# A change to a kernel

A Trainium2 kernel in Tile. Each change is traced through the code before it is run; then its result is given, and at the end why.

## The inputs

From the reference program:

~~~python
kernel_name = 'mk_adaln_ffn_d2_seqx_r4_59dd1c'
~~~

The reference program's inputs, by name, type and shape:

~~~text
x: float32 [8, 256, 512]
itok_Bx257_0_4111: int32 [8, 257]
itok_B_37_3939: int32 [8]
itok_B_0_6: int32 [8]
L0_cond_Wq: float32 [512, 512]
L0_cond_Wk: float32 [256, 512]
L0_cond_Wv: float32 [256, 512]
L0_cond_Wo: float32 [512, 512]
L0_cond_q_norm_scale: float32 [64]
L0_cond_k_norm_scale: float32 [64]
L0_cond_k_blocks: float32 [4112, 4, 16, 64]
L0_cond_v_blocks: float32 [4112, 4, 16, 64]
L0_ffn_gate_w: float32 [8, 512]
L0_ffn_W: float32 [512, 512]
L0_ffn_atoms: float32 [64, 4096]
L0_ffn_expert_atom_weights: float32 [8, 64]
L0_ffn_importance: float32 [8, 4096]
L0_ffn_mask_idx: int32 [4096]
L1_cond_W: float32 [512, 512]
L1_cond_A: float32 [8, 16, 512]
L1_cond_Bm: float32 [8, 512, 16]
L1_cond_scalings: float32 [8]
L1_ffn_gate_w: float32 [512, 8]
L1_ffn_fc1_w: float32 [8, 512, 512]
L1_ffn_fc1_b: float32 [8, 512]
L1_ffn_fc2_w: float32 [8, 512, 512]
L1_ffn_fc2_b: float32 [8, 512]
L1_ffn_alpha: float32 [8]
~~~

## The kernel

This version passes the check below. Parts that the changes do not touch are left out, as marked.

~~~python
from contextlib import ExitStack
import concourse.bass as bass
import concourse.tile as tile
from concourse import mybir
from concourse.masks import make_identity
from concourse._compat import with_exitstack
F32 = mybir.dt.float32
I32 = mybir.dt.int32
AF = mybir.ActivationFunctionType
ALU = mybir.AluOpType
AX = mybir.AxisListType
PSUM = bass.MemoryType.PSUM
DRAM = bass.MemoryType.DRAM
P = 128
B, T, D = 8, 256, 512
N = B * T
NT = N // P
NTB = N // 512
KC = D // P
H, G, HD = 8, 4, 64
HALF = HD // 2
# ... lines 22 to 25 left out
E = 8
HR = P // 2
# ... lines 28 to 30 left out
NSQ = NSC // 4
# ... lines 32 to 41 left out
class Plan:
    PAIRED, FULL = 128 * HR, 256 * HR
    def __init__(self, full, side, tiles):
        self.full = list(range(E)) + [e for e in range(E) for _ in range(full[e] - 1)]
        self.side = [e for e in range(E) for _ in range(side[e])]
        self.tiles = tiles
        self.F, self.D = len(self.full), len(self.side)
        self.n = self.F + self.D
        self.by_expert = []
        for e in range(E):
            t = P + HR * side[e]
            u = t + P * (full[e] - 1)
            early = self.FULL + P * e
            second = self.PAIRED + HR * (self.F + sum(side[:e])) - P
            whole = self.FULL + P * (E + sum(full[:e]) - e) - t
            first = HR * self.F - u
            self.by_expert.append((t, u, early + 1, second - early, whole - second, first - whole))
# ... lines 59 to 61 left out
def two_layer_kernel(ctx: ExitStack, tc: tile.TileContext, io: dict, out: bass.AP):
    nc = tc.nc
    ctx.enter_context(nc.allow_non_contiguous_dma(reason="small index, scale and bias loads"))
    const = ctx.enter_context(tc.tile_pool(name="const", bufs=1))
    dram = ctx.enter_context(tc.tile_pool(name="dram", bufs=1, space=DRAM))
    kv_new = dram.tile([N, 2 * G * HD], F32, name="kv_new")
# ... lines 68 to 71 left out
    ident = const.tile([P, P], F32, name="ident")
    make_identity(nc, ident)
    lg0 = const.tile([P, NT, E], F32, name="lg0")
    RK, BW = 16, 32
    aTg = const.tile([P, KC, B, BW], F32, name="aTg")
    GB = const.tile([P, B // 4, D], F32, name="GB")
    def in_a_row(products, late=False):
        for j, product in enumerate(products):
            if j == 0:
                first = product()
                if late:
                    tc.keep_in_program_order(first)
# ... lines 84 to 100 stand in the diff
        for d in range(KC):
            nc.tensor.transpose(pt[:, d, :], parts[:, d * P : (d + 1) * P], ident)
        nc.vector.tensor_reduce(
            dst,
            pt.rearrange("p d (o c) -> p d c o", o=KC)[:, :, :E, :],
            AX.X,
            ALU.add,
        )
    def routing_constants(pool, plan=None, late=False, quads=False):
        after = tc.keep_in_program_order if late else lambda ins: ins
# ... lines 111 to 139 left out
        if plan:
            fixed_i = pool.tile([P, 6, E], I32, name="fixed_i")
            for j, values in enumerate(zip(*plan.by_expert)):
# ... lines 143 to 174 left out
        part = pool.tile([P, 1], F32, name="part")
        after(nc.vector.tensor_copy(part, part_i))
# ... lines 177 to 180 left out
        return earlier, ahead, same_e, below_e, count, tok, part, fixed, ones
    def ranks(*args):
        return finished(ranks_in_parts(*args))
    def ranks_in_parts(pool, psum, consts, sel, tags=("route_a", "route_b")):
# ... lines 185 to 188 left out
        pst = psum.tile([n, P], F32, name="pst", tag=tags[0])
        nc.tensor.transpose(pst, flat_sel, ident)
# ... lines 191 to 226 left out
        at = pool.tile(each, F32, name="at")
# ... lines 228 to 252 left out
    def fill_slots(keep, pool, psum, tag, consts, slot, rem, cf, n, at_once, quads, ways=1, hots=None):
        count, tok, part = consts[4:7]
# ... lines 255 to 264 left out
        wide = P // ways if ways > 1 else 2 * n
# ... lines 266 to 326 left out
        if ways > 1:
            parts = pool.tile([P, P], F32, name="parts")
# ... lines 329 to 349 left out
    def route_early(keep, pool, psum, consts, sel, coef, tag, hots):
# ... lines 351 to 353 left out
        _, prk = yield from ranks_in_parts(pool, psum, consts, sel, ("misc", "misc"))
# ... lines 355 to 374 left out
        slot = pool.tile([P, 2 * nt], F32, name="slot")
# ... lines 376 to 381 left out
    def route(keep, pool, psum, consts, plan, sel, coef, tag, beside=None, skip=0, quads=False):
# ... lines 383 to 431 left out
        slot = pool.tile(both, F32, name="slot")
# ... lines 433 to 450 left out
        filled = finished(
# ... lines 452 to 474 left out
        at = pool.tile(each, F32, name="at")
# ... lines 476 to 511 left out
        slot = pool.tile([P, 2 * NT], F32, name="slot")
# ... lines 513 to 542 left out
    def shifted_exp(pool, val, ex):
        each = list(val.shape)
        mx = pool.tile(each[:2], F32, name="mx")
# ... lines 546 to 550 left out
    def normalized(pool, val):
        each = list(val.shape)
        sm = pool.tile(each[:2], F32, name="sm")
# ... lines 554 to 578 left out
    def columns(lists, s):
        first, have = [(f, have) for f, have in lists if f <= s][-1]
# ... lines 581 to 592 left out
    def multiplied(py, xT, weights, experts):
# ... lines 594 to 603 left out
        in_a_row(
# ... lines 605 to 614 left out
    def transposed(dst, src):
        for k in range(KC):
            nc.tensor.transpose(dst[:, k, :], src[:, k * P : (k + 1) * P], ident)
    def turned(pool, psum, xs, copy=nc.vector.tensor_copy):
        pa = psum.tile([P, KC, P], F32, name="pa")
        transposed(pa, xs)
        xsT = pool.tile([P, KC, P], F32, name="xsT")
        copy(xsT, pa)
# ... lines 623 to 640 left out
    op = ost.enter_context(tc.tile_pool(name="op", bufs=1, side="right"))
    woT = op.tile([P, KC, D], F32, name="woT")
    gwo = op.tile([P, KC, BW], F32, name="gwo")
    nc.gpsimd.memset(gwo, 0.0)
    oTs = {}
    def load_delta(half, pool, engines, bufs, tag="raw", paced=False, cuts=1):
        dsrc = delta_d[: D * D, :].rearrange("(c p r) e -> c p r e", p=P, r=D)
        QD = D // 4
        places = [(k, slice(j * QD, (j + 1) * QD)) for k in range(HK) for j in range(4)]
        raws = []
        def read():
            k, cols = places[len(raws)]
            raw = pool.tile([P, QD, E], F32, name="raw", tag=tag, bufs=bufs)
            nc.sync.dma_start(raw, dsrc[half * HK + k][:, cols, :])
            raws.append(raw)
        for _ in range(bufs):
            read()
        for n, (k, cols) in enumerate(places):
            for part in range(cuts):
                yield
                step = QD // cuts
                first = cols.start + part * step
                copy = engines[n % len(engines)](
                    delta[half][:, k, :, first : first + step],
                    raws[n][:, part * step : (part + 1) * step, :].rearrange("p r e -> p e r"),
                )
                if paced:
                    tc.keep_in_program_order(copy)
# ... lines 669 to 676 left out
    def output_rows(i, psum, pool, tag="misc"):
        ph = psum.tile([P, D], F32, name="ph", tag=tag)
        for k in range(KC):
            nc.tensor.matmul(
                ph,
                oTs[i // 2][:, k, (i % 2) * P : (i % 2 + 1) * P],
# ... lines 683 to 685 left out
            )
            if k == KC // 2 - 1:
                yield
        h = pool.tile([P, D], F32, name="h", bufs=2)
        nc.scalar.copy(h, ph)
# ... lines 691 to 697 stand in the diff
        idxp = att.enter_context(tc.tile_pool(name="idxp", bufs=2))
        qtp = att.enter_context(tc.tile_pool(name="qtp", bufs=3))
        kvp = [att.enter_context(tc.tile_pool(name="kvp0", bufs=1))]
        place_ap = att.enter_context(tc.tile_pool(name="place_ap", bufs=1))
        put_i = place_ap.tile([P, NSC], I32, name="put_i")
# ... lines 703 to 706 left out
        dp = proj.enter_context(tc.tile_pool(name="dp", bufs=1))
        wkv = dp.tile([P, KC, 512], F32, name="wkv")
        blocks = [
            dp.tile([P, KC, 512], F32, name=f"xb{j}", tag="xb", bufs=2) for j in range(NTB + 1)
# ... lines 711 to 713 left out
        gw = ap.tile([P, KC, BW], F32, name="gw")
# ... lines 715 to 718 left out
        eaw = dp.tile([E, 2, ATOMS], F32, name="eaw")
        nc.scalar.dma_start(eaw[:, 0, :], io["eaw"])
        nc.sync.dma_start(blocks[0], xsrc[:, :, :512])
        kv_i = ap.tile([P, B], I32, name="kv_i")
        nc.sync.dma_start(kv_i, io["kv_lens"].partition_broadcast(P))
        inv = dp.tile([P, HALF], F32, name="inv")
        nc.sync.dma_start(inv, io["inv_freq"].partition_broadcast(P))
        gains = {}
        for src in ("k_scale", "q_scale"):
            gains[src] = dp.tile([P, HD], F32, name=f"gain_{src}")
# ... lines 729 to 731 left out
        nc.sync.dma_start(blocks[1], xsrc[:, :, 512:1024])
        imp = dp.tile([P, NSC, E], F32, name="imp")
# ... lines 734 to 737 left out
        mcol_i = dp.tile([P, NSC], I32, name="mcol_i")
# ... lines 739 to 743 left out
        for j in range(2):
            atoms.append(dp.tile([P, P, NSQ], F32, name=f"atoms{j}", tag="spread", bufs=2))
# ... lines 746 to 753 left out
        for j in range(2, NTB + 1):
            cols = slice(j % NTB * 512, (j % NTB + 1) * 512)
            nc.sync.dma_start(blocks[j], xsrc[:, :, cols])
# ... lines 757 to 759 left out
        emx = dp.tile([E, 1], F32, name="emx")
        nc.vector.tensor_reduce(emx, share, AX.X, ALU.max, negate=True)
        esm = dp.tile([E, 1], F32, name="esm")
        nc.scalar.activation(share, share, AF.Exp, bias=emx, accum_out=esm)
        nc.vector.reciprocal(esm, esm)
        nc.vector.tensor_scalar(share, share, esm, None, ALU.mult)
        nc.vector.tensor_copy(eaw[:, 1, :], share)
        kcos = dp.tile([P, NT, HD], F32, name="kcos")
        ksin = dp.tile([P, NT, HD], F32, name="ksin")
        qcos = ap.tile([P, NT, HD], F32, name="qcos")
        qsin = ap.tile([P, NT, HD], F32, name="qsin")
        lo_, hi_ = slice(0, HALF), slice(HALF, HD)
        rot = ExitStack()
        wp = rot.enter_context(tc.tile_pool(name="wp", bufs=1, side="right"))
# ... lines 774 to 822 left out
        WU = 3 * P
# ... lines 824 to 858 left out
        NCOL = B // 2
# ... lines 860 to 869 left out
        part = ap.tile([P, 3], F32, name="part")
        nc.vector.tensor_copy(part, part_i)
        odd = part[:, 2:3]
        def of_partition(name, by_batch):
            pairs = by_batch.rearrange("p (c o) -> p o c", o=2)
            dst = ap.tile([P, NCOL], F32, name=name)
# ... lines 876 to 894 left out
        slots = WIN // BLOCK
# ... lines 896 to 922 left out
        held = ap.tile([P, NCOL], F32, name="held")
# ... lines 924 to 930 left out
        far = dp.tile([P, WIN], F32, name="far")
        nc.vector.tensor_copy(far, far_i)
        slot_at = ap.tile([P, 1], F32, name="slot_at")
        nc.vector.tensor_scalar(slot_at, part[:, 0:1], float(BLOCK), None, ALU.mult)
        nc.vector.tensor_scalar(far, far, slot_at, None, ALU.subtract)
        near = []
        for col in range(NCOL):
            n = dp.tile([P, WIN], F32, name=f"near{col}")
# ... lines 939 to 943 left out
            near.append(n)
        def find_blocks(psum, rs):
# ... lines 946 to 950 left out
            nc.vector.tensor_tensor(
                each,
                held[:, :, None, None].to_broadcast(full),
                ident.rearrange("p (o q) -> p o q", o=2)[:, None, :, 32 : 32 + NCAND]
# ... lines 955 to 957 left out
            pc = psum.tile([P, NCB], F32, name="pc", tag="psd")
# ... lines 959 to 965 left out
            nc.scalar.copy(cand, pc)
# ... lines 967 to 973 left out
            pb = psum.tile([P, NCOL, 2, 4], F32, name="pb", tag="psd")
# ... lines 975 to 983 left out
            for o in range(2):
                nc.scalar.copy(
# ... lines 986 to 988 left out
        j_i = dp.tile([P, B, NCAND], I32, name="j_i")
# ... lines 990 to 1010 left out
        code_i = dp.tile([P, B, NCAND], I32, name="code_i")
# ... lines 1012 to 1016 left out
        nc.vector.tensor_tensor(code0, code0, tbase, ALU.add)
        tbase_r = tbase.rearrange("p b j -> p (b j)")
        code_r = code0.rearrange("p b j -> p (b j)")
        idx_old = ap.tile([P, B, NCK], I32, name="idx_old")
        idx_new = ap.tile([P, B, NCK], I32, name="idx_new")
# ... lines 1022 to 1028 stand in the diff
            nc.vector.tensor_scalar(t, t, 0.5, None, ALU.is_lt)
            which = idxp.tile([P, NCB], F32, name="which")
            nc.vector.scalar_tensor_tensor(
                which, code_r, offb, t, ALU.add, ALU.mult
            )
# ... lines 1034 to 1046 left out
            nc.vector.tensor_scalar(idx_old[:, b, :], old, offb, None, ALU.add)
# ... lines 1048 to 1050 left out
        def gather_old(b):
            r = b % 3
            kv_rows[b] = [
                kvp[r // 2].tile([P, 2 * G * HD], F32, name=f"kv{r}", bufs=NCK)
# ... lines 1055 to 1069 left out
        def squares(src, heads, pool):
            sq = pool.tile([P, heads, HD], F32, name="sq")
# ... lines 1072 to 1075 left out
        def rotated(i, heads, src, ctab, stab, dst, pool):
            full = [P, heads, HD]
            half = [P, heads, HALF]
            xb = pool.tile(full, F32, name="xrot")
            for dst_h, src_h in ((lo_, hi_), (hi_, lo_)):
                nc.vector.tensor_tensor(
                    xb[:, :, dst_h],
                    src[:, :, src_h],
                    stab[:, i, None, dst_h].to_broadcast(half),
                    ALU.mult,
                )
            nc.vector.tensor_tensor(
                dst, src, ctab[:, i, None, :].to_broadcast(full), ALU.mult
            )
            nc.vector.tensor_tensor(dst, dst, xb, ALU.add)
        def query_parts(i, xcols, psum, tag, pool, early=False):
            pq = psum.tile([P, H * HD], F32, name="pq", tag=tag)
# ... lines 1093 to 1098 left out
            q3 = pq.rearrange("p (h d) -> p h d", d=HD)
            qr = pool.tile([P, H, HD], F32, name="qr")
            rotated(i, H, q3, qcos, qsin, qr, pool)
            ms = squares(q3, H, pool)
            by, eps = 1.0 / (HD * SCALE * SCALE), epss[:, 1:2]
            if early:
                nc.scalar.activation(ms, ms, AF.Sqrt, bias=eps, scale=by)
                nc.vector.reciprocal(roots[:, i, :], ms)
# ... lines 1107 to 1114 left out
        def queries_turned(qrs, psum, tag):
            QT = qtp.tile([P, KC, T], F32, name="QT")
            for t, qr in enumerate(qrs):
# ... lines 1118 to 1137 left out
        with proj:
            qp = proj.enter_context(tc.tile_pool(name="qp", bufs=3))
            psq = proj.enter_context(tc.tile_pool(name="psq", bufs=3, space=PSUM))
            dw = proj.enter_context(tc.tile_pool(name="dw", bufs=3))
            psd = proj.enter_context(tc.tile_pool(name="psd", bufs=3, space=PSUM))
            def keys_values(i):
                xb = blocks[i // 4]
# ... lines 1145 to 1166 left out
            QD = D // 4
            w0s = {}
            def load_base(c, part):
                cols = slice(part * QD, (part + 1) * QD)
                w0s[c, part] = dw.tile([P, QD], F32, name="w0", bufs=4)
                nc.sync.dma_start(w0s[c, part], io["w0T"][c * P : (c + 1) * P, cols])
            def spread_base(c, part):
                cols = slice(part * QD, (part + 1) * QD)
                w0 = w0s.pop((c, part))
                spread = dp.tile([P, QD, E], F32, name="spread", bufs=2)
# ... lines 1177 to 1198 left out
            pw = [
# ... lines 1200 to 1230 left out
            place = dp.tile([P, NSC], F32, name="place")
# ... lines 1232 to 1235 left out
            aside_i = dp.tile([P, NSC], I32, name="aside_i")
            nc.gpsimd.iota(aside_i, pattern=[[0, NSC]], base=D * D, channel_multiplier=1)
            aside = dp.tile([P, NSC], F32, name="aside")
            nc.vector.tensor_copy(aside, aside_i)
            nc.vector.tensor_tensor(aside, aside, place, ALU.subtract)
            below = dp.tile([P, P], F32, name="below")
# ... lines 1242 to 1251 left out
            again = dp.tile([P, NSC], F32, name="again")
            def sum_same(k):
                prow = psd.tile([P, P], F32, name="prow", tag="psd")
                nc.tensor.transpose(
                    prow, mcol[:, k : k + 1].to_broadcast([P, P]), ident
                )
                same = dw.tile([P, P], F32, name="same")
# ... lines 1259 to 1261 left out
                before = dw.tile([P, P], F32, name="before")
# ... lines 1263 to 1274 left out
                nc.scalar.copy(sums[:, k, :], psm)
# ... lines 1276 to 1280 left out
            def later(tile, src, rs):
                nc.scalar.copy(tile[:, 0, :1], rs[:, :1])
# ... lines 1283 to 1311 left out
            qq = proj.enter_context(tc.tile_pool(name="qq", bufs=2, side="right"))
            QTs, rows = {}, {}
            for b in range(2):
                rows[b] = [
                    query_rows(
                        i, blocks[NTB][:, :, i * P : (i + 1) * P], psq, "pkv", qq, early=True
                    )
                    for i in range(2 * b, 2 * b + 2)
# ... lines 1320 to 1335 stand in the diff
        wop = att.enter_context(tc.tile_pool(name="wop", bufs=1))
        kvp.append(att.enter_context(tc.tile_pool(name="kvp1", bufs=1)))
        bp = att.enter_context(tc.tile_pool(name="bp", bufs=2))
        xq = att.enter_context(tc.tile_pool(name="xq", bufs=2))
        sp = att.enter_context(tc.tile_pool(name="sp", bufs=4))
        er = att.enter_context(tc.tile_pool(name="er", bufs=1))
        ps_s = att.enter_context(tc.tile_pool(name="ps_s", bufs=2, space=PSUM))
        ps_p = att.enter_context(tc.tile_pool(name="ps_p", bufs=2, space=PSUM))
        ps_o = att.enter_context(tc.tile_pool(name="ps_o", bufs=2, space=PSUM))
        def queries(b):
            xb = xq.tile([P, KC, T], F32, name="xb", bufs=3)
            nc.sync.dma_start(xb, xsrc[:, :, b * T : (b + 1) * T])
            def tile_of(t):
                qr = yield from query_parts(
                    2 * b + t, xb[:, :, t * P : (t + 1) * P], ps_o, "misc", xq
# ... lines 1351 to 1353 left out
        def turn_query(b, t, qr):
# ... lines 1355 to 1357 left out
            def turn():
                pt = ps_o.tile([P, KC, P], F32, name="pt", tag="misc")
                for m in range(KC):
                    nc.tensor.transpose(pt[:, m, :], qflat[:, m * P : (m + 1) * P], ident)
                nc.scalar.copy(QTs[b][:, :, t * P : (t + 1) * P], pt)
            to_turn.append(turn)
        def prepared(b):
            kvs = kv_rows[b]
            KT = bp.tile([P, G // 2, 2 * WIN], F32, name="KT")
            for u in range(G // 2):
                pk = ps_o.tile([P, NCK, P], F32, name="pk", tag="misc")
                for c in range(NCK):
                    nc.tensor.transpose(
                        pk[:, c, :], kvs[c][:, u * P : (u + 1) * P], ident
# ... lines 1372 to 1379 left out
            mask = bp.tile([P, T // P, WU], F32, name="mask")
            for t in range(T // P):
                nc.vector.scalar_tensor_tensor(
                    mask[:, t, :],
                    posb[:, t * P : t * P + WU],
                    NEG * 1e-4,
                    band,
                    ALU.mult,
# ... lines 1388 to 1418 stand in the diff
                    op0=ALU.add,
                    op1=ALU.max,
                    accum_out=mx[:, r : r + 1],
                )
                ss.append(s)
            m = 2 * u + j
            root = roots[:, 2 * b + t, 2 * m : 2 * m + 2]
            nc.vector.scalar_tensor_tensor(mx, mx, -1.0, root, ALU.mult, ALU.mult)
            for r in range(2):
                nc.scalar.activation(
                    ss[r],
                    ss[r],
                    AF.Exp,
                    bias=mx[:, r : r + 1],
# ... lines 1433 to 1451 stand in the diff
                for r in range(2):
# ... lines 1453 to 1466 stand in the diff
                lambda k=k: nc.tensor.matmul(
                    pg[k * BW : (k + 1) * BW, :],
                    gwo[:, k, :],
                    oTs[b][:, k, :],
# ... lines 1471 to 1475 left out
            parts = sp.tile([P, T], F32, name="parts", bufs=1)
            nc.vector.tensor_copy(parts, pg)
            yield
            pt = ps_o.tile([P, T // P, P], F32, name="pt", tag="misc")
            for t in range(T // P):
                nc.tensor.transpose(pt[:, t, :], parts[:, t * P : (t + 1) * P], ident)
# ... lines 1482 to 1495 left out
        def start_sums(b):
            rows = slice(b * T, (b + 1) * T)
            xin = xq.tile([P, T // P, D], F32, name="xin", tag="xb", bufs=3)
# ... lines 1499 to 1503 left out
        def find_first():
            first = slice(0, PLAN0.tiles)
            hot = []
            def hots(j):
                if j % 8 == 0:
                    hot.append(xq.tile([P, 8, P], F32, name="hot", tag="xb", bufs=3))
                return hot[-1][:, j % 8 : j % 8 + 4, :]
            choose(er, first)
            yield
            found = yield from route_early(
# ... lines 1514 to 1520 stand in the diff
        with tc.manual_schedule(engines={mybir.EngineType.PE}):
            finished(prepared(0))
            beside = iter(())
            for b in range(B):
                if b + AHEAD < B:
                    if b + AHEAD > 2:
                        find_rows(b + AHEAD)
                    gather_old(b + AHEAD)
# ... lines 1529 to 1535 stand in the diff
                tiles = queries(b + 2) if b < B - 2 else [None, None]
                if b < B - 2:
                    start_sums(b)
                if b == B - 3:
                    start_sums(b + 1)
                    start_sums(b + 2)
                if b == 1:
                    for rest in sums_d:
                        nc.sync.dma_start(rest[N:, :], zero)
                if b == 2:
# ... lines 1546 to 1552 stand in the diff
                        copies = (nc.scalar.copy, nc.scalar.copy)
                    elif WO.get((b, step)) is not None:
                        unit = output_rows(WO[b, step], ps_o, sp)
                    keys = iter(())
                    if step == 1 and b + 1 < B:
# ... lines 1558 to 1583 stand in the diff
                        pass
                    if last:
                        weigh_values(*last[:3], last[4])
                    if (b, step) == (4, 2):
                        beside = find_first()
# ... lines 1589 to 1594 left out
                    if step == 1 and b + 1 < B:
                        ks = range(min(LATER * b, NSC), min(LATER * (b + 1), NSC))
                        if ks:
                            held = bp.tile([P, 1], F32, name="held")
                            nc.vector.tensor_scalar(
                                held, readies[b + 1][1][:, 0, :1], 1.0, None, ALU.is_lt
                            )
                            entries = bp.tile([P, len(ks), E], F32, name="entries")
                            nc.vector.tensor_scalar(
                                entries, sums[:, ks[0] : ks[-1] + 1, :], held, None, ALU.mult
# ... lines 1605 to 1611 stand in the diff
            weigh_values(*last[:3], last[4])
            finished(gate_rows(B - 1))
    def load_cond(pool):
        wc = pool.tile([P, KC, D], F32, name="wc")
        nc.scalar.dma_start(wc, io["w1T"].rearrange("(c p) o -> p c o", p=P))
        return wc
    def other_side(srcs, dst, psum, tag="misc"):
        pw = psum.tile([P, KC, P], F32, name="pw", tag=tag)
        for k, src in enumerate(srcs):
            nc.tensor.transpose(pw[:, k, :], src, ident)
        nc.any.tensor_copy(dst, pw.rearrange("p c r -> p (c r)"))
    def load_adapters(keep, fold):
# ... lines 1624 to 1627 left out
        gw1 = keep.tile([P, KC, BW], F32, name="gw1")
        nc.gpsimd.memset(gw1, 0.0)
        nc.scalar.dma_start(gw1[:, :, :E], io["gate1"].rearrange("(c p) e -> p c e", p=P))
# ... lines 1631 to 1651 left out
        pick = keep.tile([P, B, BW], F32, name="pick")
        nc.gpsimd.memset(pick, 0.0)
        nc.vector.tensor_scalar(pick[:, :, :RK], colf, 0.0, None, ALU.is_equal)
        scaled = fold.tile([P, B, BW], F32, name="scaled")
        nc.vector.tensor_scalar(scaled, pick, scal, None, ALU.mult)
        return aT, bT, gw1, use, pick, scaled
    def fold_adapters(keep, fold, psum, aT, bT, gw1, use, pick, scaled):
        an = keep.tile([P, D], F32, name="an")
        bn = fold.tile([P, KC, P], F32, name="bn")
        other_side([aT[:, k, :] for k in range(KC)], an, psum, "pga0")
        other_side(
            [bT[:, k * P : (k + 1) * P] for k in range(KC)], bn.rearrange("p c r -> p (c r)"), psum, "pga1"
        )
        for g in range(B // 4):
            pgb = psum.tile([P, D], F32, name="pgb", tag="misc" if g else "pga0")
# ... lines 1667 to 1673 left out
            nc.scalar.copy(GB[:, g, :], pgb)
        pbg = psum.tile([P, E], F32, name="pbg", tag="pga1")
        for k in range(KC):
            nc.tensor.matmul(
                pbg, bn[:, k, :], gw1[:, k, :E], start=(k == 0), stop=(k == KC - 1)
            )
        for b in range(B):
            nc.vector.tensor_scalar(
# ... lines 1682 to 1688 stand in the diff
            return pool.tile(shape, F32, name=name, tag=tag)
        for d in range(KC):
            pga = psum.tile([P, B, BW], F32, name="pga", tag=f"pga{d // 2}")
            nc.tensor.matmul(
                pga, an[:, d * P : (d + 1) * P], pick, start=True, stop=True
            )
            nc.scalar.copy(aTg[:, d], pga)
        seen_through(
            gwc,
# ... lines 1698 to 1705 stand in the diff
        for d in range(KC):
            gates = aTg[:, d, :, RK : RK + E]
            nc.vector.tensor_tensor(
                gates, gates, gwc[:, d, None, :].to_broadcast([P, B, E]), ALU.add
            )
# ... lines 1711 to 1715 left out
    def slots0(lists, owner_i, s0, end, plan=None):
        with ExitStack() as ffn:
            sx = ffn.enter_context(tc.tile_pool(name="sx0", bufs=4))
            sw = ffn.enter_context(tc.tile_pool(name="sw0", bufs=2))
            ps_a = ffn.enter_context(tc.tile_pool(name="ps_a0", bufs=2, space=PSUM))
            ps_y = ffn.enter_context(tc.tile_pool(name="ps_y0", bufs=3, space=PSUM))
            yield ps_y
            F = plan.F if plan else 0
# ... lines 1724 to 1727 left out
            def turn(s):
                copy = nc.scalar.copy if plan and s < E else nc.vector.tensor_copy
                return turned(sw, ps_a, xs.pop(s), copy)
# ... lines 1731 to 1734 left out
            for s in range(s0, end):
                if plan and s < F:
                    experts = [plan.full[s]]
                else:
# ... lines 1739 to 1741 left out
                    experts = [own[j]] + ([plan.side[j]] if plan else [])
                if s + AHEAD_ROWS < end:
                    fetch(s + AHEAD_ROWS)
                py = ps_y.tile([P, D], F32, name="py")
                multiplied(py, xT.pop(s), lambda k: delta[k // HK][:, k % HK], experts)
                y = sx.tile([P, D], F32, name="y")
                _, token, weight = columns(lists, s)
# ... lines 1749 to 1756 left out
    with ExitStack() as ffn:
        tp = ffn.enter_context(tc.tile_pool(name="tp0", bufs=1))
        lp = ffn.enter_context(tc.tile_pool(name="lp", bufs=1))
        ps_r = ffn.enter_context(tc.tile_pool(name="ps_r", bufs=1, space=PSUM))
        relayout = load_delta(1, lp, (nc.gpsimd.tensor_copy, nc.scalar.copy), 8)
# ... lines 1762 to 1764 left out
        for _ in relayout:
# ... lines 1766 to 1768 left out
        def beside_routing():
            for i in range(EARLY + 2, NT):
                finished(output_rows(i, ps_y0, tp, "py"))
            for _ in range(SOME):
# ... lines 1773 to 1776 left out
        lists0.append((E, found))
        owner0.append(owner_i)
    ost.close()
    wp1 = ctx.enter_context(tc.tile_pool(name="wp1", bufs=1, side="right"))
# ... lines 1781 to 1783 left out
    def load_first(e, after):
        nc.scalar.copy(w1[:, 0, e, :1], after[:, :1])
        nc.sync.dma_start(w1[:, :, e, :], io["fc1_w"][e].rearrange("(c p) o -> p c o", p=P))
    def load_second(part, e, after=None):
        if after is not None:
            nc.scalar.copy(w2[part][:, 0, e, :1], after[:, :1])
        nc.sync.dma_start(
            w2[part][:, :, e, :],
            io["fc2_w"][e].rearrange("(c p) o -> p c o", p=P)[:, PARTS2[part]],
# ... lines 1793 to 1796 left out
    rdy = ready1.enter_context(tc.tile_pool(name="rdy", bufs=1, side="right"))
    wc = load_cond(rdy)
# ... lines 1799 to 1801 left out
    def run_rest(left_i, places, run):
        with tc.If(number(left_i, 2 * N) > 0):
            with tc.tile_pool(name="mk", bufs=1) as mk:
                used_i = mk.tile([P, 1], I32, name="used_i")
                with ExitStack() as tables:
                    mp = tables.enter_context(tc.tile_pool(name="mp", bufs=1))
                    ps = tables.enter_context(tc.tile_pool(name="ps_m", bufs=1, space=PSUM))
                    have = route_rest(mk, mp, ps, places, used_i)
                with tc.For_i(0, number(used_i, NREST), 1) as s:
                    one = []
                    for j, of_all in enumerate(have):
                        one.append(mk.tile([P, 1], of_all.dtype, name=f"one{j}"))
# ... lines 1814 to 1824 left out
    for _ in run0:
        pass
    def rest0(lists, owner_i):
        for _ in slots0(lists, owner_i, 0, 1):
            pass
    run_rest(left_i, places, rest0)
    with ExitStack() as cond:
# ... lines 1832 to 1842 stand in the diff
        x1T = xtp.tile([P, KC, N], F32, name="x1T")
        ps_c = cond.enter_context(tc.tile_pool(name="ps_c", bufs=5, space=PSUM))
        quads = [[2 * (4 * g + j) + t for j in range(4)] for g in range(B // 4) for t in range(2)]
        def read(i):
            part = [
# ... lines 1848 to 1850 left out
            for j in range(2):
                nc.sync.dma_start(part[j], sums_d[j][i * P : (i + 1) * P, :])
            nc.vector.tensor_tensor(part[0], part[0], part[1], ALU.add)
            return part[0]
        def turn(i, x1, pool, tag):
            pt = pool.tile([P, KC, P], F32, name="pt", tag=tag)
            for k in range(KC):
                nc.tensor.transpose(pt[:, k, :], x1[:, k * P : (k + 1) * P], ident)
            nc.scalar.copy(x1T[:, :, i * P : (i + 1) * P], pt)
        def inner(q):
            px = ps_l.tile([P, P], F32, name="px", tag="route_a")
            in_a_row(
                lambda j=j, k=k: nc.tensor.matmul(
                    px[j * BW : (j + 1) * BW, :],
# ... lines 1865 to 1872 left out
            xa = xab.tile([P, P], F32, name="xa")
            nc.scalar.copy(xa, px)
            pl = ps_l.tile([P, 4, BW], F32, name="pl", tag="route_b")
            nc.tensor.transpose(pl.rearrange("p j c -> p (j c)"), xa, ident)
            nc.vector.tensor_copy(lg1[:, 4 * q : 4 * q + 4, :], pl[:, :, RK : RK + E])
            return xa
        def outer(q, xa):
            pcs = [ps_c.tile([P, D], F32, name="pc") for i in quads[q]]
            in_a_row(
                lambda j=j: nc.tensor.matmul(
                    pcs[j],
                    xa[j * BW : (j + 1) * BW, :],
                    GB[j * BW : (j + 1) * BW, q // 2, :],
# ... lines 1886 to 1890 left out
            for j, (i, pc) in enumerate(zip(quads[q], pcs)):
                for k in range(KC):
                    nc.tensor.matmul(
                        pc,
                        x1T[:, k, i * P : (i + 1) * P],
                        wc[:, k, :],
# ... lines 1897 to 1899 left out
                g = xab.tile([P, D], F32, name="g", tag="g", bufs=2)
                nc.scalar.copy(g, pc)
                at = (4 * q + j) * P
                nc.scalar.dma_start(g_d[at : at + P, :], g)
        with ExitStack() as held:
# ... lines 1905 to 1908 left out
            for q, quad in enumerate(quads):
                for j, i in enumerate(quad):
                    turn(i, x1[i], *((ps_c, "pc") if q == 0 and j else (ps_t, "pt")))
                xas.append(inner(q))
            for i in x1:
                tc.keep_in_program_order(
# ... lines 1915 to 1942 left out
    def slots1(lists, owner_i, s0, end, plan=None):
        with ExitStack() as moe:
# ... lines 1945 to 1950 left out
            F = plan.F if plan else 0
# ... lines 1952 to 2005 left out
            def second_half(s, hs):
                py = ps_y.tile([P, D], F32, name="py")
# ... lines 2008 to 2014 left out
                _, token, weight = columns(lists, s)
# ... lines 2016 to 2025 left out
            for s in range(s0, end):
                had = first_half(s, xT.pop(s))
# ... lines 2028 to 2067 left out
):
# ... lines 2069 to 2076 left out
    half = np.arange(HALF, dtype=np.float32) / np.float32(HALF)
# ... lines 2078 to 2119 left out
~~~

## The check

Each version is built for the chip and then run in the instruction-level simulator with its race detector on. The run must end, and the outputs must be finite and agree with the reference within bounds. A version can fail by a data race, a semaphore race, a deadlock, NaN or inf, wrong values, a read of memory that it has not written, or a refusal by the build. The simulator fills memory that was never written with NaN and refuses most reads of bytes that still belong to an earlier tile. Tile gives a tile its slot at its first write; tiles of one tag take their slots in the order in which the code first writes them, while other ready work may be reordered; a deadlock over slots is found when the kernel is built.

## Change 1, to the kernel above

~~~diff
--- before.py
+++ after.py
@@ -84,17 +84,19 @@
             else:
                 with tc.high_priority():
                     tc.keep_in_program_order(product())
-    def seen_through(dst, blocks, gate, pool, banks, copy, **tags):
-        acc = banks("acc", [P, D])
+    def seen_through(dst, blocks, gate, wns, pool, banks, copies, **tags):
         for o in range(KC):
             pw = banks("pw", [P, KC, P])
             for k, src in enumerate(blocks(o)):
                 nc.tensor.transpose(pw[:, k, :], src, ident)
-            wn = pool.tile([P, D], F32, name="wn", **tags)
-            copy(wn, pw.rearrange("p c r -> p (c r)"))
-            nc.tensor.matmul(
-                acc[o * BW : (o + 1) * BW, :], gate[:, o, :], wn, start=True, stop=True
-            )
+            copies[o % 2](wns[o], pw.rearrange("p c r -> p (c r)"))
+        acc = banks("acc", [P, D])
+        in_a_row(
+            lambda o=o: nc.tensor.matmul(
+                acc[o * BW : (o + 1) * BW, :], gate[:, o, :], wns[o], start=True, stop=True
+            )
+            for o in reversed(range(KC))
+        )
         parts = pool.tile([P, D], F32, name="parts", **tags)
         nc.scalar.copy(parts, acc)
         pt = banks("pt", [P, KC, P])
@@ -691,7 +693,7 @@
         nc.scalar.dma_start(h_d[i * P : (i + 1) * P, :], h)
     EARLY = 9
     WO = {(b, 3): b - 1 for b in range(1, 6)}
-    WO |= {(6, 1): 5, (6, 3): 6, (7, 1): 7, (7, 3): 8}
+    WO |= {(6, 0): 5, (6, 2): 6, (7, 0): 7, (7, 2): 8}
     with ExitStack() as att:
         ap = att.enter_context(tc.tile_pool(name="ap", bufs=1))
         wq = ap.tile([P, KC, 512], F32, name="wq")
@@ -1022,7 +1024,9 @@
         def find_rows(b):
             offb = off[:, b : b + 1]
             t = idxp.tile([P, NCB], F32, name="t")
-            nc.vector.tensor_scalar(t, tbase_r, offb, None, ALU.add)
+            first = nc.vector.tensor_scalar(t, tbase_r, offb, None, ALU.add)
+            if b > 2:
+                tc.keep_in_program_order(first)
             nc.vector.scalar_tensor_tensor(
                 t, t, float(T - 1), t, ALU.subtract, ALU.mult
             )
@@ -1320,16 +1324,27 @@
                 ]
                 if b == 0:
                     QTs[b] = queries_turned(rows[b], psd, "psd")
+            wns = [
+                half[:, j * D : (j + 1) * D]
+                for half in (
+                    dp.tile([P, QD, E], F32, name="wn", tag="spread", bufs=2).rearrange(
+                        "p a e -> p (a e)"
+                    )
+                    for _ in range(2)
+                )
+                for j in range(2)
+            ]
             seen_through(
                 gwo[:, :, :E],
                 lambda o: [woT[:, k, o * P : (o + 1) * P] for k in range(KC)],
                 gw,
+                wns,
                 qq,
                 lambda name, shape: psd.tile(
                     shape, F32, name=name, tag="pw0" if name == "acc" else "psd",
                     bufs=1 if name == "acc" else 3,
                 ),
-                nc.scalar.copy,
+                (nc.scalar.copy, nc.vector.tensor_copy),
             )
             QTs[1] = queries_turned(rows[1], psd, "psd")
         otp = ost.enter_context(tc.tile_pool(name="otp", bufs=1, side="right"))
@@ -1388,31 +1403,29 @@
                     ALU.min,
                 )
             readies[b] = KT, mask
-        def scores(b, t, u):
+        def scores(b, t, u, j):
             QT, (KT, mask) = QTs[b], readies[b]
-            pss = []
-            for m in (2 * u, 2 * u + 1):
-                ps = ps_s.tile([P, 2, 512], F32, name="ps")
-                pss += [(m, r, ps[:, r, :WU]) for r in range(2)]
-            for m, r, part in pss:
+            m = 2 * u + j
+            ps = ps_s.tile([P, 2, 512], F32, name="ps")
+            for r in range(2):
                 nc.tensor.matmul(
-                    part,
+                    ps[:, r, :WU],
                     QT[r * HD : (r + 1) * HD, m, t * P : (t + 1) * P],
                     KT[r * HD : (r + 1) * HD, u, t * P : t * P + WU],
                     start=True,
                     stop=True,
                 )
-            return [part for _, _, part in pss], mask, sp.tile([P, 4], F32, name="sm")
+            return ps, mask
         def softmax(b, t, u, j, had):
-            pss, mask, sm4 = had
-            sm = sm4[:, 2 * j : 2 * j + 2]
-            mx = sp.tile([P, 2], F32, name="mx")
+            ps, mask = had
+            sm = sp.tile([P, 2], F32, name="sm", bufs=2)
+            mx = sp.tile([P, 2], F32, name="mx", bufs=2)
             ss = []
             for r in range(2):
                 s = sp.tile([P, WU], F32, name="s", bufs=6)
                 nc.vector.tensor_tensor_reduce(
                     out=s,
-                    in0=pss[2 * j + r],
+                    in0=ps[:, r, :WU],
                     in1=mask[:, t, :],
                     scale=1.0,
                     scalar=NEG,
@@ -1433,19 +1446,25 @@
                     scale=root[:, r : r + 1],
                     accum_out=sm[:, r : r + 1],
                 )
-            return ss
-        def turn_shares(j, ss, pT, copies):
+            nc.vector.reciprocal(sm, sm)
+            wide = oTs[b][:, m, t * P : (t + 1) * P]
+            nc.scalar.copy(
+                wide.rearrange("p (r d) -> p r d", d=HD),
+                sm[:, :, None].to_broadcast([P, 2, HD]),
+            )
+            return ss, wide
+        def turn_shares(j, shares, pT, copies):
+            ss, wide = shares
             for r in range(2):
-                pp = ps_p.tile([P, WU], F32, name="pp")
-                for c in range(3):
-                    nc.tensor.transpose(
-                        pp[:, c * P : (c + 1) * P], ss[r][:, c * P : (c + 1) * P], ident
-                    )
-                copies[r](pT[:, r, :, j, :], pp.rearrange("p (c q) -> p c q", q=P))
+                pp = ps_p.tile([P, 4, P], F32, name="pp")
+                parts = [ss[r][:, c * P : (c + 1) * P] for c in range(3)] + [wide] * r
+                for c, part in enumerate(parts):
+                    nc.tensor.transpose(pp[:, c, :], part, ident)
+                n = len(parts)
+                copies[r](pT[:, 3 * r : 3 * r + n, j, :], pp[:, :n, :])
         def weigh_values(b, t, u, pT):
             kvs, oT = kv_rows[b], oTs[b]
-            po2 = ps_o.tile([P, 2, 2, P], F32, name="po", tag="misc")
-            po, pr = po2[:, 0], po2[:, 1]
+            po = ps_o.tile([P, 2, P], F32, name="po", tag="misc")
             o = oT[:, 2 * u : 2 * u + 2, t * P : (t + 1) * P]
             v0 = G * HD + 2 * u * HD
             for c in range(3):
@@ -1453,14 +1472,11 @@
                     nc.tensor.matmul(
                         po[r * HD : (r + 1) * HD].rearrange("p m q -> p (m q)"),
                         kvs[t + c][:, v0 + r * HD : v0 + (r + 1) * HD],
-                        pT[:, r, c].rearrange("p m q -> p (m q)"),
+                        pT[:, 3 * r + c].rearrange("p m q -> p (m q)"),
                         start=(c == 0),
                         stop=(c == 2),
                     )
-            for j in range(2):
-                nc.tensor.transpose(pr[:, j, :], o[:, j, :], ident)
-            nc.scalar.copy(o, pr)
-            nc.vector.tensor_tensor(o, po, o, ALU.mult)
+            nc.vector.tensor_tensor(o, po, pT[:, 6], ALU.mult)
         def gate_rows(b):
             pg = ps_o.tile([P, T], F32, name="pg", tag="misc")
             in_a_row(
@@ -1514,7 +1530,7 @@
                 dpool, er, ps_o, consts0, sel0[:, first, :], coef0[:, first, :], "e", hots
             )
             lists0.append((0, found))
-        last = None
+        last, none = None, iter(())
         def turn_last(j):
             if last:
                 turn_shares(j, last[3][j], last[4], copies)
@@ -1529,7 +1545,7 @@
                     gather_new(b + AHEAD)
                 if b == B - 2:
                     beside = load_delta(
-                        0, xq, (nc.scalar.copy,), 3, tag="xb", paced=True, cuts=2
+                        0, xq, (nc.vector.tensor_copy,), 3, tag="xb", paced=True, cuts=2
                     )
                     next(beside)
                 oTs[b] = otp.tile([P, KC, T], F32, name="oT", bufs=4)
@@ -1546,7 +1562,7 @@
                     consts0 = finished(making0)
                 for step in range(4):
                     t, u = step // 2, step % 2
-                    unit = iter(())
+                    unit = none
                     copies = (nc.scalar.copy, nc.vector.tensor_copy)
                     if step % 2 == 0 and tiles[t]:
                         unit = tiles[t]
@@ -1558,26 +1574,22 @@
                         keys = prepared(b + 1)
                     if step == 1 and b:
                         gate = gate_rows(b - 1)
-                    had = scores(b, t, u)
+                    filled = unit is not none
+                    had = [scores(b, t, u, 0)]
+                    if filled:
+                        had.append(scores(b, t, u, 1))
                     turn_last(0)
-                    shares = [softmax(b, t, u, 0, had)]
+                    shares = [softmax(b, t, u, 0, had[0])]
                     if step in (1, 2) and b:
                         next(gate, None)
                     next(unit, None)
                     next(keys, None)
                     if (4, 2) < (b, step) < (6, 0):
                         next(beside, None)
+                    if not filled:
+                        had.append(scores(b, t, u, 1))
                     turn_last(1)
-                    shares.append(softmax(b, t, u, 1, had))
-                    nc.vector.reciprocal(had[2], had[2])
-                    nc.scalar.copy(
-                        oTs[b][:, 2 * u : 2 * u + 2, t * P : (t + 1) * P].rearrange(
-                            "p m (r d) -> p m r d", d=HD
-                        ),
-                        had[2].rearrange("p (m r) -> p m r", r=2)[:, :, :, None].to_broadcast(
-                            [P, 2, 2, HD]
-                        ),
-                    )
+                    shares.append(softmax(b, t, u, 1, had[1]))
                     for _ in unit:
                         pass
                     for _ in keys:
@@ -1605,7 +1617,7 @@
                             )
                             for j, k in enumerate(ks):
                                 add_delta(k, entries[:, j, :])
-                    pT = sp.tile([P, 2, 3, 2, P], F32, name="pT", bufs=1)
+                    pT = sp.tile([P, 7, 2, P], F32, name="pT", bufs=1)
                     last = b, t, u, shares, pT
             for j in range(2):
                 turn_last(j)
@@ -1682,7 +1694,7 @@
                 pick[:, b, RK : RK + E], pbg, use[:, b : b + 1], None, ALU.mult
             )
         return an, gw1, pick
-    def fold_gate(an, gw1, pick, wc, wns, gwc, psum, banks):
+    def fold_gate(an, gw1, pick, wc, wns, pool, gwc, psum, banks):
         free = iter(banks)
         def bank(name, shape):
             pool, tag = (psum, "acc") if name == "acc" else next(free)
@@ -1698,8 +1710,9 @@
             lambda o: [wc[:, k, o * P : (o + 1) * P] for k in range(KC)],
             gw1,
             wns,
+            pool,
             bank,
-            nc.scalar.copy,
+            (nc.scalar.copy, nc.vector.tensor_copy),
             tag="g",
             bufs=2,
         )
@@ -1832,11 +1845,15 @@
         xab = cond.enter_context(tc.tile_pool(name="xab", bufs=4, side="right"))
         ps_t = cond.enter_context(tc.tile_pool(name="ps_t1", bufs=1, space=PSUM))
         ps_l = cond.enter_context(tc.tile_pool(name="ps_l", bufs=1, space=PSUM))
-        with tc.tile_pool(name="ps_g", bufs=1, space=PSUM) as ps_g:
+        with (
+            tc.tile_pool(name="ps_g", bufs=1, space=PSUM) as ps_g,
+            tc.tile_pool(name="fw", bufs=1, side="right") as fw,
+        ):
             gwc = xab.tile([P, KC, E], F32, name="gwc", bufs=1)
             folding = fold_adapters(rp0, rp0, ps_g, *adapters)
             banks = [(ps_t, "pt"), (ps_g, "misc"), (ps_l, "route_a"), (ps_l, "route_b"), (ps_g, "misc")]
-            fold_gate(*folding, wc, xab, gwc, ps_g, banks)
+            wns = [fw.tile([P, D], F32, name=f"wn{o}") for o in range(KC)]
+            fold_gate(*folding, wc, wns, xab, gwc, ps_g, banks)
         dst_.close()
         rp = ctx.enter_context(tc.tile_pool(name="rp", bufs=1))
         xtp = cond.enter_context(tc.tile_pool(name="xtp", bufs=1, side="right"))
~~~

### Trace

**Step 1. Hunks in order.**
- `seen_through`: four `pw` banks are turned into `wns[o]` on alternating engines. Then `acc` gets four matmuls in reversed order through `in_a_row`.
- `WO`: rows 5 to 8 move to (6,0), (6,2), (7,0), (7,2).
- `find_rows`: the first Vector op is kept in program order for b > 2.
- Projection call: `wns` comes from two `dp` tiles of tag "spread".
- `scores` works per j; `softmax` has its own `sm`, `mx` with bufs=2, and writes `wide` into `oTs[b]`.
- `turn_shares` also turns `wide`; `pT` becomes [P,7,2,P]; `weigh_values` multiplies by `pT[:, 6]`.
- `none` sentinel; `load_delta` copies on Vector; the step loop is reordered.
- `fold_gate` gets `wns` and `pool`; a new pool `fw` sits on the right side.

**Step 2. `seen_through` shapes and bits.** For o = 3, 2, 1, 0 the output is `acc[96:128]`, `[64:96]`, `[32:64]`, `[0:32]`, each 512 fp32, one bank. Does a later `start=True` wipe an earlier strip? The PSUM page of the Trainium skill gives the zero region as the bank times the quadrants written, and each strip is exactly one quadrant. K is 128 in all four, so no two row tiles meet. All 128 partitions of `acc` are written before `nc.scalar.copy(parts, acc)`.

**Step 3. Projection `wns`.** [P, QD, E] is 128·8 = 1024 elements, so `j * D : (j + 1) * D` gives 0:512 and 512:1024 in each of two tiles. The list has four entries for o = 0..3. Writers: Scalar for 0 and 2, Vector for 1 and 3, all before the matmuls. Two tiles fit the tag's bufs=2, so neither waits on the other. Earlier "spread" users lie in lines left out; those that are printed precede the call. The old `wn` leaves `qq`, so space shrinks there.

**Step 4. `fold_gate`.** `free` yields pt, misc, route_a, route_b for the `pw` tiles, then misc for `pt`; `acc` takes its own tag. The second misc use waits for the copy of `pw` 1, which precedes the matmuls. Does the local `pool` in `bank` shadow the new parameter? It is local to `bank`; the argument passed to `seen_through` is the outer one, `xab`. `parts` takes tag "g" with bufs=2, as the later `g` does. `fw` holds 4·2 KiB = 8 KiB and is closed before `xtp` (x1T, 32 KiB) opens on the same side. The total beside `dst_` cannot be formed.

**Step 5. Layout of the reciprocal.** `sm` is [P,2], broadcast to [P,2,64], and written to `oTs[b][:, m, t*P:(t+1)*P]`, with m = 2u + j defined above in `softmax`. For r = 0, `parts` has 3 entries, so n = 3 and the copy goes to `pT[:, 0:3, j]`. For r = 1 it has 4, so the copy goes to `pT[:, 3:7, j]`. Index 6 therefore holds wide transposed: partition r·64+d, column q, value 1/sum. `po[r*HD:(r+1)*HD]` has the same partition meaning and columns (j, q). `pT[:, 3 * r + c]` matches the old `pT[:, r, c]`. The product is [P,2,P] everywhere, with one PSUM input on Vector, which is legal. Writing `o` over `wide` comes after the transposes that read it, a tracked dependency.

**Step 6. PSUM.** `pp` is 4·128 fp32 = 2 KiB, one bank; `ps` is two banks, two buffers; `po` is 1 KiB in a one-bank slot. The sum is 4 + 2 + 2 = 8 banks.

**Step 7. Does `wide` deadlock over `oT` slots?** `oT` has bufs=4, so `oTs[6]` takes the slot of `oTs[2]`, which is read last by `output_rows(5)`. `wide` of (6,0) j=0 is traced before that unit. PE is in program order: scores 0 and 1, turns of (5,3), first half of the unit, turn 1, rest of the unit. None of these reads `oTs[6]`. The first PE reader is `turn_last(0)` at (6,1), behind the whole unit. With the old table, `output_rows(5)` would begin after that turn and close a cycle; `(6, 0): 5` prevents it. For b = 7, `oTs[3]` has rows 6 and 7 at (6,2) and (7,0), and the first PE reader of `oTs[7]` is at (7,1). For b = 4 and 5, the old rows ended at (2,3) and (4,3). `gate_rows(2)` and `gate_rows(3)` are earlier than the last rows of `oTs[2]` and `oTs[3]`.

**Step 8. Could small buffers or kept order close that cycle instead?** While `wide` of (6,0) waits, `sm` j=0 and j=1 fill both slots. The third `sm` is needed only at (6,1), after the unit. `mx` is freed by the exponentials, which do not need `oT`. `s` has six slots: four from the last step and two free for j=0; `turn_last(0)` frees two for j=1. `h`'s scalar copy is not needed by PE before (6,1), and Scalar's ready work may pass the waiting copy. The paced copies now sit on Vector. The earlier Vector work there (reduces, reciprocals, pT copies of (5,3)) does not read the waiting `wide`.

**Step 9. Score slots.** When filled, (b,0) asks for two `ps` slots before `turn_last(0)`. These are released by the previous step's four reduces, whose `s` slots were already free (j=0) or came free with that step's own `turn_last(0)` (j=1). When not filled, j=1 scores come after `turn_last(0)` and still before `softmax(..., 1, had[1])`. `prepared(b + 1)` only sets `readies[b + 1]`. `had` has two entries on either path. `none` is exhausted and shared, so `next(unit, None)` is harmless.

**Step 10. `misc` slots.** At (6,2) and (7,2), gate's `pt` is traced before `ph`; its later consumers are partly left out. `ph` stays open across turn 1, which uses `ps_p`, not misc. `po` follows the finished unit. At (6,1) one unit fewer runs beside `keys`. No printed request needs three misc tiles held at once.

**Step 11. `find_rows` and `load_delta`.** `first` is the instruction returned by `tensor_scalar`, used as other kept Vector instructions are. Its inputs `tbase_r` and `off` are ready long before. The raw tiles have the same tag, count and order; only the reading engine changes, and fp32 SBUF operands are legal on Vector.

**Step 12. Space in `sp`.** `pT` grows from 6144 to 7168 bytes; `sm` and `mx` each lose two small buffers. Net growth is just under 1 KiB, and the total cannot be formed from the printed lines.

**Step 13. Weighing.** No fault was found. The riskiest new access is the early write and PE read of `wide` in a recycled `oT` slot; `WO |= {(6, 0): 5, (6, 2): 6, (7, 0): 7, (7, 2): 8}` puts the old tile's last reader ahead of it. What remains is the unseen space total and the hidden users of "spread". The forecast is that the version passes.

Verdict before the run: it passes the check (chance of passing: 84 in 100).

### Result

The version passed the check.

## Why change 1 passed

A near version deadlocked:

~~~text
DeadlockException: Deadlock detected!
Tile oT_3983 (needed by I-4008, InstTensorCopy from kernel.py::1451) is waiting for a slot of tag 'oT' (without tag= or offset=, a tile's tag is its name) of pool 'otp' (bufs=4); all of that tag's slots are held by oT_2305, oT_2725, oT_3125, oT_3595.
Tile sm_4064 (needed by I-4071, InstActivation from kernel.py::1441) is waiting for a slot of tag 'sm' (without tag= or offset=, a tile's tag is its name) of pool 'sp' (bufs=2); all of that tag's slots are held by sm_3998, sm_4023.
[cut]
~~~

From that version to this one:

~~~diff
--- before.py
+++ after.py
@@ -694,5 +694,5 @@
     EARLY = 9
     WO = {(b, 3): b - 1 for b in range(1, 6)}
-    WO |= {(6, 1): 5, (6, 3): 6, (7, 1): 7, (7, 3): 8}
+    WO |= {(6, 0): 5, (6, 2): 6, (7, 0): 7, (7, 2): 8}
     with ExitStack() as att:
         ap = att.enter_context(tc.tile_pool(name="ap", bufs=1))
~~~

Each `wide` is now written in `softmax` straight into `oTs[b]` and read by PE in `turn_shares`, one step later and ahead of `weigh_values`. `oT` has `bufs=4`, so `oTs[6]` can only take the slot of `oTs[2]`, whose last reader is `output_rows(5)` (5 // 2 = 2).

PE runs under `manual_schedule`, in code order. With `(6, 1): 5`, step (6,1) issues `turn_last(0)`, whose r = 1 turn transposes `wide` of `oTs[6]`, before `next(unit, None)` starts row 5. The turn waits for `oTs[6]`, that waits for the release of `oTs[2]`, and the release waits for row 5 behind the turn.

The message names this: `oT_3983` lacks a slot, held by four older `oT` tiles. `sm_4064` lacks one too, because both held `sm` tiles (likely those of (6,0)) still await their copies into `oTs[6]`; that wait follows from the first.

`(6, 0): 5` finishes row 5 inside (6,0), where `turn_last` still reads batch 5. Likewise `(6, 2): 6` and `(7, 0): 7` retire `oTs[3]` before `turn_last(0)` at (7,1).

The starting kernel could keep `(6, 1): 5`: its first PE read of `oTs[6]` was `transpose(pr[:, j, :], o[:, j, :], ident)` in `weigh_values`, after the unit was drained. The deciding rule, slots plus fixed PE order, comes from the code and the message.

The trace in hindsight. The forecast was right. Step 7 decided it: it named row 5 as the last reader of `oTs[2]`, `turn_last(0)` at (6,1) as the first PE reader of `oTs[6]`, and the cycle under the old table. Step 8 also foresaw the two full `sm` slots. The recount gives 4 + 2 + 2 = 8 banks, `pT` from 6144 to 7168 bytes, and 8 KiB in `fw`. Steps 3, 4, 10 and 12 rested partly on left-out lines: other users of "spread", the pool totals, and the gate consumers. The pass settles these for the build and simulator; nothing was run on a chip.

To carry over. When a change moves the first write or first in-order PE read of a recycled tile earlier, find the last reader of the tile whose slot it takes and check that this reader is issued on PE before the new read.
